# A change to a kernel

A Trainium2 kernel in raw Bass. Each change is traced through the code before it is run; then its result is given, and at the end why.

## The kernel

This version passes the check below. Parts that the changes do not touch are left out, as marked.

~~~python
from contextlib import ExitStack
import concourse.bass as bass
from concourse import mybir
F32 = mybir.dt.float32
BF16 = mybir.dt.bfloat16
F16 = mybir.dt.float16
I32 = mybir.dt.int32
U32 = mybir.dt.uint32
U16 = mybir.dt.uint16
ALU = mybir.AluOpType
ACT = mybir.ActivationFunctionType
AX = mybir.AxisListType
P = 128
# ... lines 14 to 18 left out
class Handoff:
    def __init__(self, ready, freed, slots, first=0):
        self.ready, self.freed, self.slots, self.first = ready, freed, slots, first
    def after(self, jobs):
        assert jobs % 2 == 0
        return Handoff(self.ready, self.freed, self.slots, self.first + jobs)
    def wait_free(self, pe, q):
        if q >= self.slots:
            p = self.first + q - self.slots
# ... lines 28 to 39 left out
        self.eng, self.sem, self.n = eng, sem, 0
# ... lines 41 to 44 left out
    def wait(self, but=0):
        if self.n > but:
            self.eng.wait_ge(self.sem, self.n - but)
def gps_layer(nc, x, src, dst, norm_g, norm_b, W1, a_src1, a_dst1, b1, W2, a_src2, a_dst2, b2, Wu, bu,
              w_qkv, w_proj, b_proj, router_w, w_gate, w_up, w_down, ws_gate, ws_up, ws_down, sg_w, sg_b,
              out):
    N, D = x.shape
    KD = D // P
    NT = 10
    T = N // NT
# ... lines 55 to 59 left out
    G = -(-N // DG)
# ... lines 61 to 66 left out
    NE = router_w.shape[1]
    HS = ws_gate.shape[1]
    NTM = (2 * N + NE * (P - 1)) // P
    assert T * NT == N and T * EC == E and T <= P and G <= 512 and NTM % 2 == 1
    NG = [(i * G, min(G, N - i * G)) for i in range(DG)]
    with ExitStack() as ctx:
        def sem(name):
            return ctx.enter_context(nc.semaphore(name))
        arena = ctx.enter_context(nc.sbuf_tensor("arena", [P, ARENA], F32))
        ps = [ctx.enter_context(nc.psum_tensor(f"bank{i}", [P, 512], F32)) for i in range(8)]
        def words(off, n, dt=F32):
            v = arena[:, off:off + n]
            return v if dt == F32 else v.bitcast(dt)
# ... lines 80 to 96 left out
        iota = small(G)
# ... lines 98 to 122 left out
        F0 = B0 + NT * D
        C0 = F0 + 4 * 193 * NT
        D0 = C0 + KD * N
        E0 = D0 + KD * N
# ... lines 127 to 133 left out
        mixed_dram = scratch("mixed_rows", [N, D], F32)
        xg_dram = scratch("expert_in", [NTM * P, D], F32)
        yg_dram = scratch("expert_out", [NTM * P, D], F32)
# ... lines 137 to 148 left out
        s_cnt = sem("bucket_counts")
        s_chunks = sem("bucket_chunks")
        s_starts = sem("bucket_starts")
        s_startrow = sem("start_row")
        s_cmp = sem("chunk_cmp")
        s_bk = sem("chunk_bucket")
# ... lines 155 to 171 left out
        rescale = words(B0, N).rearrange("p (t m) -> p t m", t=NT)
        var2 = words(B0 + N, NT)
        std2 = words(B0 + N + NT, NT)
        rstd2 = words(B0 + N + 2 * NT, NT)
        avec = words(F0 + 4 * C1, 2 * D)
        xnT = words(C0, KD * N).rearrange("p (k n) -> p k n", k=KD)
        xmT = words(D0, KD * N).rearrange("p (k n) -> p k n", k=KD)
        w1x = words(E0, 776 * KD).rearrange("p (k h n) -> p k h n", k=KD, h=2)
        h1 = words(F0, 772 * NT).rearrange("p (t h c) -> p t h c", t=NT, h=H1)
        ttr_junk = words(F0, 4 * C1).rearrange("p (b c) -> p b c", b=4)
# ... lines 182 to 206 left out
        rank_tmp = words(F0 - 1120, 960).rearrange("p (i c b) -> p i c b", i=2, c=16)
        rank = words(F0 - 160, EC)
# ... lines 209 to 228 left out
        assert m <= F0 - 1120, (m, F0)
        wq = words(E0, D * KD).rearrange("p (k n) -> p k n", k=KD)
        mixT = words(D0, KD * N).rearrange("p (k n) -> p k n", k=KD)
# ... lines 232 to 279 left out
        assert m <= F0
        m = C0
        mask = words(m, NT * N // 2, BF16).rearrange("p (t n) -> p t n", t=NT)
        m += NT * N // 2
        NPT = 3
        out1T_at = m
        ptile = words(m, NPT * N).rearrange("p (b n) -> p b n", b=NPT)
        m += NPT * N
        ubuf = words(m, 2 * N).rearrange("p (b n) -> p b n", b=2)
        m += 2 * N
        tbuf = words(m, 2 * N).rearrange("p (b n) -> p b n", b=2)
        m += 2 * N
        rowbuf = words(m, 3 * N).rearrange("p (b n) -> p b n", b=3)
        m += 3 * N
        diags = words(m, 2 * N).rearrange("p (b n) -> p b n", b=2)
        m += 2 * N
        junk = words(m, N, BF16).rearrange("p (b n) -> p b n", b=2)
        m += N
# ... lines 298 to 304 left out
        out1T = words(out1T_at, KD * N).rearrange("p (k n) -> p k n", k=KD)
        assert KD * N <= 9 * N
        h2 = words(F0, NT * H2 * (C2 + 1)).rearrange("p (t h c) -> p t h c", t=NT, h=H2)
        m = F0 + NT * H2 * (C2 + 1)
        out2 = words(m, NT * H2 * C2).rearrange("p (t h c) -> p t h c", t=NT, h=H2)
        m += NT * H2 * C2
        out2T = words(m, H2 * N).rearrange("p (h n) -> p h n", h=H2)
        m += H2 * N
        wub = [words(A0 + CW16 + NT * D, D), words(m, D)]
        assert m + D <= C0 and A0 + CW16 + NT * D + D <= F0
# ... lines 315 to 338 left out
        row_order = []
        for first, H in ((0, H1), (H1, H2)):
            row_order.append(("s", first))
            for n in range(first, first + H):
                row_order += [("a", n), ("b", n)] + [("s", n + 1)] * (n + 1 < first + H)
        def row_no(kind, n):
            return row_order.index((kind, n))
        s_b2 = sem("b2_in")
        s_res = [sem(f"residual_in{i}") for i in range(2)]
        s_fin = sem("gnn_psum")
# ... lines 349 to 363 stand in the diff
        m += 2 * KS * T
        assert m <= 36004, m
        m = 36004
        xgb = words(m, 2 * D).rearrange("p (b n) -> p b n", b=2)
        m += 2 * D
        xgT = words(m, 2 * D).rearrange("p (b k n) -> p b k n", b=2, k=KD)
# ... lines 370 to 375 stand in the diff
        m = WB[1] + 3 * KD * D
        gs = words(m, 2 * D).rearrange("p (b n) -> p b n", b=2)
        m += 2 * D
        hh = words(m, 2 * D).rearrange("p (b n) -> p b n", b=2)
        m += 2 * D
        hT = words(m, 2 * D).rearrange("p (b k n) -> p b k n", b=2, k=KD)
        m += 2 * D
        yb = words(m, 2 * D).rearrange("p (b n) -> p b n", b=2)
        m += 2 * D
        assert m <= 36004, m
# ... lines 386 to 394 left out
        lg = route(NT * 9).rearrange("p (t e) -> p t e", t=NT)
# ... lines 396 to 398 left out
        oh = route(2 * NT * NE).rearrange("p (k t e) -> p k t e", k=2, t=NT)
        picked = route(NT * NE, BF16).rearrange("p (t e) -> p t e", t=NT)
        ex = route(NT * NE).rearrange("p (t e) -> p t e", t=NT)
        ex2 = route(NT * 2).rearrange("p (t k) -> p t k", t=NT)
        esum = route(NT)
        erec = route(NT)
        pk = route(NT * 2).rearrange("p (t k) -> p t k", t=NT)
        psum2 = route(NT)
        prec = route(NT)
        gate = route(NT * 2).rearrange("p (t k) -> p t k", t=NT)
        alpha = route(NT)
        oma = route(NT)
        sgb = route(1)
        slotf = route(2 * NT).rearrange("p (k t) -> p k t", k=2)
        sloti = route(2 * NT, I32).rearrange("p (k t) -> p k t", k=2)
        slt_tmp = route(2 * NT * NE).rearrange("p (k t e) -> p k t e", k=2, t=NT)
        ecnt_i = route(2, I32)
        ech_b = route(2, BF16)
        estart = route(NE, BF16)
        eend = route(1)
        ecmp = route(NTM, BF16)
        etile_i = route(NTM, I32)
        eused_i = route(NE, I32)
        block = ctx.enter_context(nc.Block())
        tp, dv, sc, pl = nc.tensor, nc.vector, nc.scalar, nc.gpsimd
        rowsplit = [(0, T // 5 * 5 - 5), (T - 5, 5)]
        def rows_dma(q, to, frm, s):
            for a, n in rowsplit:
                q.dma_start(to[a:a + n], frm[a:a + n]).then_inc(s, 16)
# ... lines 428 to 434 stand in the diff
        s_sloti = sem("row_slots")
        s_rows = sem("rows_scattered")
        s_exin = sem("softmax_in")
        s_exout = sem("softmax_exp")
        s_sgp = sem("shared_gate_psum")
        s_sup = sem("shared_up_psum")
        s_ssil = sem("shared_silu")
        s_sh = sem("shared_h")
        s_shT = sem("shared_hT_psum")
# ... lines 444 to 465 left out
        def over_tiles(eng, tile):
            tile(0, 0)
            tile(1, 1)
            with eng.Fori(1, NTM // 2 - 1) as i:
                tile(2 * i, 0)
                tile(2 * i + 1, 1)
            for j in range(NTM - 3, NTM):
                tile(j, j % 2)
        def first_two(j):
            return isinstance(j, int) and j < 2
        def use(j, b):
            return (j - b) // 2 + 1 if isinstance(j, int) else None
        def wait_use(eng, s, j, b, each, ago=0):
            if isinstance(j, int):
                eng.wait_ge(s, each * ((j - b) // 2 + 1 - ago))
            else:
# ... lines 482 to 500 stand in the diff
            load_expert(1)
            for e in range(2, NE):
                through = sp.value_load(eused_i[0:1, e - 1:e], min_val=1, max_val=NTM + 1)
                sp.wait_ge(s_y, through)
                load_expert(e)
            for t in range(NT):
                sp.wait_ge(s_comb, 2 * (t + 1))
                rows_dma(sp, out_rows[:, t], x2[0:T, t], s_fout)
            sp.wait_ge(s_fout, 32 * NT)
        def ffn_pool(pool):
# ... lines 511 to 516 left out
            pool.wait_ge(s_sloti, 1)
            pool.wait_ge(s_zero, 16 * NTM)
            pool.wait_ge(s_xf, NT)
            for t in range(NT):
                for k in range(2):
                    pl.indirect_dma_start(xg_dram[:, :], bass.IndirectOffsetOnAxis(ap=sloti[0:T, k, t:t + 1], axis=0),
                                          xf[0:T, t], None).then_inc(s_rows, 16)
            for e in range(NE):
                expert_ready(e)
            pool.wait_ge(s_yout[0], 16 * (NTM // 2 + 1))
            pool.wait_ge(s_yout[1], 16 * (NTM // 2))
            for q in range(2 * NT):
                if q >= NGB:
                    pool.wait_ge(s_comb, q - NGB + 1)
                pl.indirect_dma_start(gath[0:T, q % NGB], None, yg_dram[:, :],
                                      bass.IndirectOffsetOnAxis(ap=sloti[0:T, q % 2, q // 2:q // 2 + 1], axis=0))\
                    .then_inc(s_gath[q % NGB], 16)
        def ffn_pe(pe):
            pe.wait_ge(s_fin_taken, 2 * NT)
            for t in range(NT):
                pe.wait_ge(s_xf, t + 1)
                for hf in range(2):
                    q = 2 * t + hf
                    FT.wait_free(pe, q)
                    for i in range(3):
                        k = 3 * hf + i
                        ins = tp.transpose(ps[q % 4][:, i * T:(i + 1) * T], xf[0:T, t, k * P:(k + 1) * P], ident[0:T, 0:T])
# ... lines 544 to 575 stand in the diff
                        pe.wait_ge(s_sout, 2 * (t - 1) + hf + 1)
                    for k in range(KS):
# ... lines 578 to 583 stand in the diff
                ins = tp.matmul(ps[6][0:NE, 0:1], picked[0:T, t, :], ones_b[0:T, 0:1], start=(t == 0), stop=(t == NT - 1))
            ins.then_inc(s_cnt, 1)
            shared_up(1)
            pe.wait_ge(s_chunks, 2)
            tp.matmul(ps[6][0:1, 8:8 + NE], ech_b[0:NE, 0:1], tri[0:NE, 0:NE], start=True, stop=True)
            tp.matmul(ps[6][0:NE, 16:17], triinc[0:NE, 0:NE], ech_b[0:NE, 0:1], start=True, stop=True).then_inc(s_starts, 1)
            pe.wait_ge(s_startrow, 2)
            o = ps[5][0:T, 0:NT * NE].rearrange("p (t e) -> p t e", t=NT)
            tp.matmul(o, tri[0:T, 0:T], picked[0:T], start=True, stop=False)
            for t in range(NT - 1):
                n = NT - 1 - t
                tp.matmul(o[:, t + 1:NT], ones_b[0:T, 0:T], picked[0:T, t:t + 1].to_broadcast([T, n, NE]),
                          start=False, stop=False)
            tp.matmul(o, ones_b[0:1, 0:T], estart[0:1, 0:NE].unsqueeze(1).to_broadcast([1, NT, NE]),
# ... lines 598 to 610 stand in the diff
                for i in range(2):
                    if not first_two(j):
                        pe.wait_ge(s_hTs, 2 * j - 3 + i)
                    for k in range(3):
                        ins = tp.transpose(ps[6 + i][:, k * P:(k + 1) * P], xgb[:, b, (3 * i + k) * P:(3 * i + k + 1) * P], ident)
                        if isinstance(j, int) and j == 0 and i == 0 and k == 0:
                            ins.then_inc(s_y, 1)
                    ins.then_inc(s_xt, 1)
            def tile(j, b):
                last = isinstance(j, int) and j == NTM - 1
                e = pe.value_load(etile_i[0:1, bass.ds(j, 1)], min_val=0, max_val=NE - 1)
                at = (1 - (e & 1)) * (WB[0] - WB[1]) + WB[1]
# ... lines 623 to 669 left out
                pe.wait_ge(s_hTs, 2 * j + 2)
                ins = down(range(3, KD))
                ins.then_inc(s_y, 1)
            x_transposes(0, 0)
            over_tiles(pe, tile)
        def ffn_act(act):
            act.wait_ge(s_stats, 3)
            sc.activation(std[0:T], mv[0:T, :, 1], ACT.Sqrt, bias=epst[0:T]).then_inc(s_std, 1)
            for t in range(NT):
                q = 2 * t
# ... lines 680 to 707 stand in the diff
                for i in range(2):
                    act.wait_ge(s_xt, 2 * j + 1 + i)
                    sc.activation(xgT[:, b, 3 * i:3 * i + 3].rearrange("p k n -> p (k n)"), ps[6 + i][:, 0:384],
                                  ACT.Copy).then_inc(s_xTs, 1)
            def tile(j, b):
                last = isinstance(j, int) and j == NTM - 1
                if not (isinstance(j, int) and j + 2 >= NTM):
                    load_x(j + 2, b)
                for i in range(2):
                    act.wait_ge(s_g, 2 * j + 1 + i)
                    sc.activation(gs[:, b, i * 384:(i + 1) * 384], ps[i][:, 0:384], ACT.Silu).then_inc(s_silu, 1)
# ... lines 719 to 723 left out
                sc.activation(yb[:, b, 0:384], ps[4][:, 0:384], ACT.Copy).then_inc(s_ya, 1)
# ... lines 725 to 732 left out
        def ffn_dve(dve, step, mean_var):
            stt = dv.scalar_tensor_tensor
            mean_var().then_inc(s_stats, 1)
            dve.wait_ge(s_std, 3)
            step(dv.reciprocal(rstd[0:T], std[0:T]))
            step.wait()
            for t in range(NT):
                dv.tensor_scalar(xf[0:T, t], x2[0:T, t], mv[0:T, t, 0:1], rstd[0:T, t:t + 1], ALU.subtract, ALU.mult)\
                    .then_inc(s_xf, 1)
            for t in range(NT):
                q = 2 * t + 1
# ... lines 744 to 753 stand in the diff
            for t in range(NT):
                step(dv.max_index(ix8[0:T, t], mx8[0:T, t], lg[0:T, t, 0:NE]))
            step.wait()
            step(dv.tensor_copy(ixf[0:T], ix8[0:T, :, 0:2].rearrange("p t k -> p k t")))
            step.wait()
            for k in range(2):
                step(dv.tensor_tensor(oh[0:T, k], iota[0:T, 0:NE].unsqueeze(1).to_broadcast([T, NT, NE]),
                                      ixf[0:T, k].unsqueeze(2).to_broadcast([T, NT, NE]), ALU.is_equal))
            step.wait()
            dv.tensor_tensor(picked[0:T], oh[0:T, 0], oh[0:T, 1], ALU.add).then_inc(s_picked, 1)
# ... lines 764 to 826 stand in the diff
                    dve.wait_ge(s_up, 2 * j + 1 + i)
                    dv.tensor_tensor(hh[:, b, i * 384:(i + 1) * 384], ps[2 + i][:, 0:384], gs[:, b, i * 384:(i + 1) * 384],
                                     ALU.mult).then_inc(s_h, 1)
                    dve.wait_ge(s_ht, 2 * j + 1 + i)
                    dv.tensor_copy(hT[:, b, 3 * i:3 * i + 3].rearrange("p k n -> p (k n)"), ps[6 + i][:, 0:384]).then_inc(s_hTs, 1)
                dve.wait_ge(s_y, j + 2)
                if not first_two(j):
                    wait_use(dve, s_yout[b], j, b, 16, ago=1)
                dv.tensor_copy(yb[:, b, 384:768], ps[5][:, 0:384]).then_inc(s_yd, 1)
            over_tiles(dve, tile)
            step.wait()
            dve.wait_ge(s_sout, 2 * NT)
            for q in range(2 * NT):
# ... lines 840 to 843 left out
                stt(out=x2[0:T, t], in0=gath[0:T, q % NGB], scalar=gate[0:T, t, k:k + 1], in1=x2[0:T, t],
                    op0=ALU.mult, op1=ALU.add).then_inc(s_comb, 1)
        @block.sync
        def _(sp):
# ... lines 848 to 860 left out
            sp.wait_ge(s_bk, 1)
# ... lines 862 to 865 left out
            def load_wout(hf):
                for i, w in enumerate((Wu[0:D], w_proj)):
# ... lines 868 to 896 left out
        def _(pool):
# ... lines 898 to 906 left out
            step(pl.iota(iota_i, pattern=[[1, G]], base=0, channel_multiplier=0))
# ... lines 908 to 910 left out
            pl.affine_select(out=tri, in_=tri, compare_op=ALU.is_ge, fill=0.0, base=-1,
                             pattern=[[1, P]], channel_multiplier=-1).then_inc(s_const, 1)
            pl.affine_select(out=triinc, in_=triinc, compare_op=ALU.is_ge, fill=0.0, base=0,
                             pattern=[[1, P]], channel_multiplier=-1).then_inc(s_const, 1)
            pl.affine_select(out=later, in_=later, compare_op=ALU.is_ge, fill=0.0, base=-1,
                             pattern=[[1, EC]], channel_multiplier=-1).then_inc(s_const, 1)
            pl.tensor_copy(iota, iota_i).then_inc(s_const, 1)
# ... lines 918 to 926 left out
            for t in range(NT):
                pool.wait_ge(s_res[t % 2], 64 * (t // 2 + 1))
                pl.tensor_tensor(mixin[0:T, t], mixin[0:T, t], xin[0:T, t % 2], ALU.add).then_inc(s_resadd, 1)
            ffn_pool(pool)
        @block.tensor
        def _(pe):
# ... lines 933 to 943 left out
            def edge_counts():
                pe.wait_ge(s_br, 1)
                tp.matmul(ps[4][0:NBK, 32:33], tot0[:, :], ones_b[:, 0:1], start=True, stop=False)
                tp.matmul(ps[4][0:NBK, 32:33], tot1[0:EC1, :], ones_b[0:EC1, 0:1], start=False, stop=True).then_inc(s_cnt, 1)
            def edge_starts():
                pe.wait_ge(s_chunks, 1)
                tp.matmul(ps[5][0:1, 0:NBK], chb.bitcast(BF16)[0:NBK, 0:1], tri[0:NBK, 0:NBK], start=True, stop=True)
                tp.matmul(ps[5][0:NBK, 32:33], triinc[0:NBK, 0:NBK], chb.bitcast(BF16)[0:NBK, 0:1],
                          start=True, stop=True).then_inc(s_starts, 1)
            def edge_rank(j):
                if j == 0:
                    pe.wait_ge(s_startrow, 1)
# ... lines 956 to 964 left out
                tp.matmul(o, ones_b[0:1, 0:T], startrow[0:1, 0:NBK].unsqueeze(1).to_broadcast([1, RC, NBK]),
                          start=False, stop=True).then_inc(s_rank, 1)
            def chunk_buckets():
                pe.wait_ge(s_cmp, 1)
                tp.matmul(ps[4][0:1, 64:64 + NCH], ones_b[0:NBK, 0:1], cmpb[0:NBK, 0:NCH], start=True, stop=True).then_inc(s_bk, 1)
# ... lines 970 to 1047 left out
            for s, (mb, i) in enumerate(steps):
# ... lines 1049 to 1165 left out
        def _(act):
            def take_xT(which):
                for t in range(NT):
                    q = (which * NT + t) * 2
                    XT.wait_filled(act, q)
                    if which == 0:
                        XT.taken(sc.activation(xnT[:, 0:3, t * T:(t + 1) * T],
                                               ps[q % 4][:, 0:3 * T].rearrange("p (k n) -> p k n", k=3), ACT.Copy), q)
                    else:
                        for i in range(3):
                            ins = sc.activation(xmT[:, i, t * T:(t + 1) * T], ps[q % 4][:, i * T:(i + 1) * T],
# ... lines 1177 to 1183 left out
            for j in range(NTM):
                act.dma_start(xg_dram[j * P:(j + 1) * P], zeros).then_inc(s_zero, 16)
            act.wait_ge(s_stats, 1)
            sc.activation(std[0:T], mv[0:T, :, 1], ACT.Sqrt, bias=epst[0:T]).then_inc(s_std, 1)
            act.wait_ge(s_stats, 2)
            sc.activation(std2[0:T], var2[0:T], ACT.Sqrt, bias=epst[0:T]).then_inc(s_std, 1)
# ... lines 1190 to 1192 left out
            def take_h1(q):
                t = q // 2
                HH.wait_filled(act, q)
                sc.activation(h1[0:T, t, 0:2, 0:C1], ps[q % 4][0:T, 0:384].rearrange("p (h c) -> p h c", h=2), ACT.Copy)
                HH.taken(sc.activation(s1[0:T, t, 0].rearrange("p s a -> p (s a)"), ps[q % 4][0:T, 384:388], ACT.Copy), q)
# ... lines 1198 to 1200 left out
            for t in range(NT):
                for hf in range(2):
# ... lines 1203 to 1205 left out
                    sc.activation(ebuf[0:T, hf, 0:384], ps[hf][0:T, 0:384], ACT.Exp)
                    sc.activation(rbuf[0:T, hf, 0:384], ps[hf][0:T, 0:384], ACT.Relu).then_inc(s_kexp, 1)
            for s in range(KD * DG):
# ... lines 1209 to 1213 left out
                sc.activation(ebuf[:, s % 2, 0:n], ps[s % 2][:, 0:n], ACT.Exp)
                sc.activation(rbuf[:, s % 2, 0:n], ps[s % 2][:, 0:n], ACT.Relu).then_inc(s_qexp, 1)
            for st in range(NT):
# ... lines 1217 to 1221 left out
                sc.activation(tbuf[0:T, st % 2], counts[0:T, st, 0:N], ACT.Copy).then_inc(s_cf, 1)
            def copy_row(kind, n):
                r = row_no(kind, n)
                for i in range(DG):
                    act.wait_ge(s_rowps, 3 * r + i + 1)
                    sc.activation(rowbuf[:, "sab".index(kind), NG[i][0]:NG[i][0] + NG[i][1]], ps[i][:, 0:NG[i][1]],
                                  ACT.Copy).then_inc(s_row, 1)
            def heads(H, first):
                copy_row("s", first)
                for n in range(first, first + H):
# ... lines 1232 to 1236 left out
                    def lower(st):
# ... lines 1238 to 1240 left out
                        sc.activation(ubuf[0:T, j % 2], rowbuf[0:T, 2], ACT.Identity, bias=s02[0:T, n % 2, st:st + 1]).then_inc(s_u, 1)
# ... lines 1242 to 1244 left out
                    for st in range(NT):
# ... lines 1246 to 1249 left out
                        sc.activation(tbuf[0:T, j % 2], tbuf[0:T, j % 2], ACT.Exp).then_inc(s_e, 1)
            heads(H1, 0)
            for t in range(NT):
                q = 2 * t
                OT.wait_filled(act, q)
                for i in range(3):
                    ins = sc.activation(out1T[:, i, t * T:(t + 1) * T], ps[q % 4][:, i * T:(i + 1) * T],
                                        ACT.Identity, bias=b1col[:, i:i + 1])
                OT.taken(ins, q)
            for t in range(0, NT, 2):
                H2H.wait_filled(act, t)
                sc.activation(h2[0:T, t, :, 0:C2], ps[t % 4][0:T, 0:192].rearrange("p (h c) -> p h c", h=2), ACT.Copy)
                H2H.taken(sc.activation(s2[0:T, t].rearrange("p s a -> p (s a)"), ps[t % 4][0:T, 192:196], ACT.Copy), t)
            heads(H2, H1)
            for t in range(0, NT, 2):
                O2.wait_filled(act, t)
                act.wait_ge(s_b2, 16)
                for h in range(H2):
                    ins = sc.activation(out2T[0:C2, h, t * T:(t + 1) * T], ps[t % 4][0:C2, h * T:(h + 1) * T],
# ... lines 1269 to 1272 left out
        def _(dve):
# ... lines 1274 to 1280 left out
            step(dv.tensor_scalar(st_f[0:T], src_f[0:T], float(T), None, ALU.is_ge))
            step(dv.tensor_scalar(dg_f[0:T], dst_f[0:T], float(G), None, ALU.is_ge))
            for k in range(2, NT):
                step.wait()
                step(stt(out=st_f[0:T], in0=src_f[0:T], scalar=float(k * T), in1=st_f[0:T], op0=ALU.is_ge, op1=ALU.add))
            for k in range(2, DG):
                step.wait()
                step(stt(out=dg_f[0:T], in0=dst_f[0:T], scalar=float(k * G), in1=dg_f[0:T], op0=ALU.is_ge, op1=ALU.add))
            step.wait()
            step(stt(out=src_f[0:T], in0=st_f[0:T], scalar=-float(T), in1=src_f[0:T], op0=ALU.mult, op1=ALU.add))
            step(stt(out=dst_f[0:T], in0=dg_f[0:T], scalar=-float(G), in1=dst_f[0:T], op0=ALU.mult, op1=ALU.add))
            step(stt(out=st_f[0:T], in0=st_f[0:T], scalar=float(DG), in1=dg_f[0:T], op0=ALU.mult, op1=ALU.add))
            step.wait()
            step(stt(out=src_f[0:T], in0=src_f[0:T], scalar=float(SRS), in1=dst_f[0:T], op0=ALU.mult, op1=ALU.add))
            step.wait()
            dv.tensor_copy(edge_v[0:T], src_f[0:T])
            dv.tensor_tensor(onehot[0:T], iota[0:T, 0:NBK].unsqueeze(1).to_broadcast([T, EC, NBK]),
                             st_f[0:T].unsqueeze(2).to_broadcast([T, EC, NBK]), ALU.is_equal).then_inc(s_oh, 1)
# ... lines 1299 to 1313 left out
            step(dv.reciprocal(rstd[0:T], std[0:T]))
            step.wait()
            step(dv.tensor_tensor(var2[0:T], mv[0:T, :, 1], rstd[0:T], ALU.mult))
            step.wait()
            dv.tensor_tensor(var2[0:T], var2[0:T], rstd[0:T], ALU.mult).then_inc(s_stats, 1)
            for t in range(NT):
                dv.tensor_scalar(xs[0:T, t], xs[0:T, t], mv[0:T, t, 0:1], rstd[0:T, t:t + 1], ALU.subtract, ALU.mult)\
                    .then_inc(s_xn, 1)
            dve.wait_ge(s_std, 2)
            step(dv.reciprocal(rstd2[0:T], std2[0:T]))
            step.wait()
            dv.tensor_tensor(rescale[0:T], ident[0:T, 0:T].unsqueeze(1).to_broadcast([T, NT, T]),
                             rstd2[0:T].unsqueeze(2).to_broadcast([T, NT, T]), ALU.mult).then_inc(s_xn, 1)
# ... lines 1327 to 1332 left out
            for t in range(NT):
                q = (NT + t) * 2 + 1
                XT.wait_filled(dve, q)
                for i in range(3):
                    ins = dv.tensor_scalar(xmT[:, 3 + i, t * T:(t + 1) * T], ps[q % 4][:, i * T:(i + 1) * T],
                                           gcol[:, 3 + i:4 + i], bcol[:, 3 + i:4 + i], ALU.mult, ALU.add)
# ... lines 1339 to 1341 left out
            for k in range(KD):
                for h in range(H1):
                    for s in range(2):
                        step.wait(but=3)
                        ins = dv.tensor_tensor_reduce(ttr_junk[:, (2 * h + s) % 4], w1x[:, k, h // 2, (h % 2) * C1:(h % 2 + 1) * C1],
                                                      avec[:, s * D + h * C1:s * D + (h + 1) * C1], 1.0, 0.0,
                                                      ALU.mult, ALU.add, w1x[:, k, h // 2, 384 + 2 * s + h % 2:385 + 2 * s + h % 2])
# ... lines 1349 to 1351 left out
            def edge_totals():
# ... lines 1353 to 1356 left out
                dv.tensor_tensor(base0, tot0.unsqueeze(1).to_broadcast([P, EC, NBK]),
                                 later.unsqueeze(2).to_broadcast([P, EC, NBK]), ALU.mult)
                dv.tensor_tensor(base1[0:EC1], tot1[0:EC1].unsqueeze(1).to_broadcast([EC1, EC1, NBK]),
                                 tri[0:EC1, 0:EC1].unsqueeze(2).to_broadcast([EC1, EC1, NBK]), ALU.mult).then_inc(s_br, 1)
            def bucket_chunks():
                dve.wait_ge(s_cnt, 1)
                chi = chb.bitcast(I32)
                step(dv.tensor_scalar(chi[0:NBK, 1:2], ps[4][0:NBK, 32:33], float(P - 1), None, ALU.add))
                step.wait()
                step(dv.tensor_scalar(chi[0:NBK, 2:3], chi[0:NBK, 1:2], 7, None, ALU.arith_shift_right))
                step.wait()
                dv.tensor_copy(chb.bitcast(BF16)[0:NBK, 0:1], chi[0:NBK, 2:3]).then_inc(s_chunks, 1)
            def bucket_starts():
                dve.wait_ge(s_starts, 1)
                dv.tensor_scalar(startrow[0:1, 0:NBK], ps[5][0:1, 0:NBK], float(P), None, ALU.mult).then_inc(s_startrow, 1)
                step(dv.tensor_copy(junk8[0:NBK, 0:1], ps[5][0:NBK, 32:33]))
                step.wait()
                dv.tensor_scalar(cmpb[0:NBK, 0:NCH], iota[0:NBK, 0:NCH], junk8[0:NBK, 0:1], None, ALU.is_ge).then_inc(s_cmp, 1)
            def edge_rank(j):
# ... lines 1376 to 1378 left out
                ins = dv.tensor_tensor(rank_tmp[0:T, j % 2], ps[6 + j % 2][0:T, 0:RC * NBK].rearrange("p (c b) -> p c b", c=RC),
                                       onehot[0:T, cs, :], ALU.mult)
                ins.then_inc(s_rankfree, 1)
                dve.wait_ge(s_rankfree, j + 1)
                step(dv.tensor_reduce(rank[0:T, cs], rank_tmp[0:T, j % 2], AX.X, ALU.add))
            def edge_slots():
# ... lines 1385 to 1388 left out
                step(dv.tensor_scalar(dst_i.bitcast(I32)[0:T], slot_i[0:T], 7, None, ALU.arith_shift_right))
                step.wait()
                stt(out=slot_i[0:T], in0=src_i.bitcast(I32)[0:T], scalar=float(NCH), in1=dst_i.bitcast(I32)[0:T],
                    op0=ALU.mult, op1=ALU.add).then_inc(s_slot, 1)
                dve.wait_ge(s_bk, 1)
                dv.tensor_scalar(offs_i[0:1], ps[4][0:1, 64:64 + NCH], float(NBK - 1), float(G), ALU.min, ALU.mult).then_inc(s_offs, 1)
# ... lines 1395 to 1417 left out
            for t in range(NT):
                for hf in range(2):
# ... lines 1420 to 1422 left out
                    stt(out=kbuf[0:T, t % 2, hf * 384:(hf + 1) * 384], in0=ebuf[0:T, hf, 0:384], scalar=1.0,
                        in1=rbuf[0:T, hf, 0:384], op0=ALU.min, op1=ALU.add).then_inc(s_kfeat, 1)
# ... lines 1425 to 1429 left out
            step(dv.tensor_tensor(biasb, biasb, bias2, ALU.add))
# ... lines 1431 to 1435 left out
            for b in range(2):
                acc = ps[4 + b][:, 0:387].rearrange("p (k n) -> p k n", k=3)
                for hd in range(2):
                    r = slice(64 * hd, 64 * hd + 64)
                    dv.tensor_copy(kvb[r, 3 * b:3 * b + 3, 64 * hd:64 * hd + 64], acc[r, :, 64 * hd:64 * hd + 64])
                    ins = dv.tensor_copy(ksb[r, 3 * b:3 * b + 3, 64 * hd:64 * hd + 64],
                                         acc[r, :, 128:129].to_broadcast([64, 3, 64]))
            ins.then_inc(s_kvblk, 1)
            def mix_out(s):
# ... lines 1445 to 1449 left out
                step(dv.reciprocal(dbuf[:, 0:n], ps[6 + s % 2][:, 0:n]))
                step.wait()
                dv.tensor_tensor(mixT[:, mb, n0:n0 + n], ps[2 + s % 2][:, 0:n], dbuf[:, 0:n], ALU.mult).then_inc(s_mixT, 1)
# ... lines 1453 to 1456 left out
            step(dv.tensor_scalar(vtmp, vtab, 9, None, ALU.arith_shift_right))
# ... lines 1458 to 1472 left out
            def count_pair(i):
                for j in range(2 * i, min(2 * i + 2, NCH)):
# ... lines 1475 to 1479 left out
                    dv.tensor_tensor(o, o, ps[4 + j % 2][0:T, 0:G], ALU.add).then_inc(s_acc, 1)
# ... lines 1481 to 1485 left out
            for s in range(KD * DG):
# ... lines 1487 to 1490 left out
                stt(out=qbuf[:, s % 2, 0:n], in0=ebuf[:, s % 2, 0:n], scalar=1.0, in1=rbuf[:, s % 2, 0:n],
                    op0=ALU.min, op1=ALU.add).then_inc(s_qfeat, 1)
# ... lines 1493 to 1498 left out
            for q in range(2 * NT):
# ... lines 1500 to 1506 left out
                dv.tensor_tensor(mrow[0:T, q % 2], ps[q % 2][0:T, 0:384],
                                 biasb[0:T, hf * 384:(hf + 1) * 384], ALU.add).then_inc(s_mixrow, 1)
# ... lines 1509 to 1511 left out
            for st in range(NT):
                dve.wait_ge(s_mskT, st + 1)
                for i, (a, n) in enumerate([(0, 4), (4, 4), (8, 2)]):
                    dv.tensor_scalar(mask[0:T, a:a + n, st * T:(st + 1) * T],
                                     ps[(st % 2) * 4 + i][0:T, 0:n * T].rearrange("p (d m) -> p d m", d=n), 0.0, MASKED,
                                     ALU.is_equal, ALU.mult).then_inc(s_mask, 1)
            dve.wait_ge(s_mask, 3 * NT)
            dve.wait_ge(s_w2, 48)
            for k in range(KD):
                for h in range(H2):
                    for s in range(2):
                        step.wait(but=3)
                        ins = dv.tensor_tensor_reduce(junk[:, s, h * C2:(h + 1) * C2], w2x[:, k, h * C2:(h + 1) * C2],
                                                      avec2[:, s * 192 + h * C2:s * 192 + (h + 1) * C2], 1.0, 0.0,
                                                      ALU.mult, ALU.add, w2x[:, k, 192 + 2 * s + h:193 + 2 * s + h])
# ... lines 1527 to 1530 left out
            def heads(H, C, first, score, dest):
                def diag(kind, n, col):
# ... lines 1533 to 1535 left out
                    dv.tensor_tensor(diags[0:T, r % 2].rearrange("p (t m) -> p t m", t=NT),
                                     ident[0:T, 0:T].unsqueeze(1).to_broadcast([T, NT, T]),
                                     col.unsqueeze(2).to_broadcast([T, NT, T]), ALU.mult).then_inc(s_diag, 1)
                def largest(n, dt):
# ... lines 1540 to 1542 left out
                    step(dv.tensor_tensor_reduce(junk[0:T, dt % 2], mask[0:T, dt], rowbuf[0:T, 0], 1.0, -3.0e38,
                                                 ALU.add, ALU.max, smax[0:T, dt:dt + 1]))
                def dst_rows(n):
                    ssrc, sdst = score(n - first)
                    step.wait()
                    step(dv.tensor_tensor(zt[0:T], smax[0:T], sdst, ALU.add))
                    step(dv.tensor_scalar(s02[0:T, n % 2], ssrc, SLOPE, None, ALU.mult))
                    step.wait()
                    step(stt(out=mt[0:T], in0=zt[0:T], scalar=SLOPE, in1=zt[0:T], op0=ALU.mult, op1=ALU.max))
# ... lines 1552 to 1554 left out
                    step(stt(out=brow[0:T], in0=sdst, scalar=SLOPE, in1=mt[0:T], op0=ALU.mult, op1=ALU.subtract))
# ... lines 1556 to 1558 left out
                def rows_out(n):
# ... lines 1560 to 1565 left out
                    for b in range(NT // 2):
                        step(dv.reciprocal(rec[0:T, 2 * b:2 * b + 2],
                                           ps[3 + b][0:T, 0:2 * (C + 1)].rearrange("p (d c) -> p d c", d=2)[:, :, C]))
                    step.wait()
                    for dt in range(NT):
                        dv.tensor_scalar(dest(n - first, dt), ps[3 + dt // 2][0:T, (dt % 2) * (C + 1):(dt % 2) * (C + 1) + C],
                                         rec[0:T, dt:dt + 1], None, ALU.mult).then_inc(s_hout, 1)
                def weigh(n, st):
# ... lines 1574 to 1577 left out
                    stt(out=ptile[0:T, j % NPT], in0=tbuf[0:T, j % 2], scalar=1.0, in1=counts[0:T, st, 0:N],
                        op0=ALU.min, op1=ALU.mult).then_inc(s_pt, 1)
# ... lines 1580 to 1582 left out
                for n in range(first, first + H):
# ... lines 1584 to 1590 left out
                    for st in range(NT):
# ... lines 1592 to 1597 left out
                        stt(out=tbuf[0:T, j % 2], in0=rowbuf[0:T, 1], scalar=ssrc[:, st:st + 1], in1=ubuf[0:T, j % 2],
                            op0=ALU.add, op1=ALU.max).then_inc(s_t, 1)
# ... lines 1600 to 1607 left out
            for t in range(NT):
                q = 2 * t + 1
                OT.wait_filled(dve, q)
                for i in range(3):
                    ins = dv.tensor_scalar(out1T[:, 3 + i, t * T:(t + 1) * T], ps[q % 4][:, i * T:(i + 1) * T],
                                           b1col[:, 3 + i:4 + i], None, ALU.add)
# ... lines 1614 to 1622 left out
            for t in range(1, NT, 2):
                O2.wait_filled(dve, t)
                for h in range(H2):
                    ins = dv.tensor_scalar(out2T[0:C2, h, t * T:(t + 1) * T], ps[t % 4][0:C2, h * T:(h + 1) * T],
                                           b2col[0:C2, h:h + 1], None, ALU.add)
                O2.taken(ins, t)
            for t in range(NT):
# ... lines 1630 to 1632 left out
                for hf in range(2):
                    q = 2 * t + hf
                    dve.wait_ge(s_fin, q + 1)
                    dv.tensor_tensor(x2[0:T, t, hf * 384:(hf + 1) * 384], ps[q % 2][0:T, 0:384],
                                     mixin[0:T, t, hf * 384:(hf + 1) * 384], ALU.add).then_inc(s_fin_taken, 1)
# ... lines 1638 to 1645 left out
def kernel(**inputs):
# ... lines 1647 to 1656 left out
    for i, (shape, dtype) in enumerate(_OUTS):
# ... lines 1658 to 1663 left out
~~~

## The check

Each version is built for the chip and then run in the instruction-level simulator with its race detector on. The run must end, and the outputs must be finite and agree with the reference within bounds. A version can fail by a data race, a semaphore race, a deadlock, NaN or inf, wrong values, a read of memory that it has not written, or a refusal by the build. The simulator fills memory that was never written with NaN and refuses most reads of bytes that still belong to an earlier tile.

## Change 1, to the kernel above

~~~diff
--- before.py
+++ after.py
@@ -349,15 +349,14 @@
         s_resadd = sem("residual_added")
         xf = words(B0, NT * D).rearrange("p (t d) -> p t d", t=NT)
         xfT = words(F0, KD * N).rearrange("p (k n) -> p k n", k=KD)
-        wsgu = words(F0 + KD * N, KD * 2 * HS).rearrange("p (k n) -> p k n", k=KD)
-        m = F0 + KD * N + KD * 2 * HS
+        HG = HS + NE + 1
+        wsg = words(F0 + KD * N, KD * HG).rearrange("p (k n) -> p k n", k=KD)
+        m = F0 + KD * N + KD * HG
+        wsu = words(m, KD * HS).rearrange("p (k n) -> p k n", k=KD)
+        m += KD * HS
         KS = HS // P
         wsd = words(m, KS * D).rearrange("p (k n) -> p k n", k=KS)
         m += KS * D
-        rwx = words(m, KD * 9).rearrange("p (k n) -> p k n", k=KD)
-        m += KD * 9
-        sg_s = words(m, 2 * HS).rearrange("p (b n) -> p b n", b=2)
-        m += 2 * HS
         sg_h = words(m, 2 * HS).rearrange("p (b n) -> p b n", b=2)
         m += 2 * HS
         sg_hT = words(m, 2 * KS * T).rearrange("p (b k n) -> p b k n", b=2, k=KS)
@@ -370,6 +369,7 @@
         m += 2 * D
         WB = [ARENA - 3 * KD * D, B0]
         assert m <= WB[0], (m, WB)
+        sg_s = words(WB[0] + 2 * KD * D, NT * HS).rearrange("p (t n) -> p t n", t=NT)
         ew = [[words(w + i * KD * D, KD * D).rearrange("p (k n) -> p k n", k=KD) for i in range(3)] for w in WB]
         def expert_cols(i, at, k, c, n):
             return arena[:, bass.ds(at + ((i * KD + k) * D + c), n)]
@@ -428,7 +428,7 @@
         s_ws = sem("shared_weights_in")
         s_sgb = sem("sg_bias_in")
         s_xf = sem("xf_ready")
-        s_lg = sem("logits_psum")
+        s_lg = sem("logits_copied")
         s_picked = sem("picked")
         s_epre = sem("slot_psum")
         s_et = sem("tile_expert")
@@ -482,19 +482,21 @@
                 eng.wait_ge(s, (j - b) * (each // 2) + each * (1 - ago))
         def ffn_sync(sp):
             sp.wait_ge(s_hout, NT * (H1 + H2))
-            sp.dma_start(rwx[:, :, 0:NE], router_w.rearrange("(k p) n -> p k n", p=P)).then_inc(s_ws, 16)
-            sp.dma_start(rwx[:, :, NE:NE + 1], sg_w.rearrange("(k p) n -> p k n", p=P),
+            sp.dma_start(wsg[:, :, HS:HS + NE], router_w.rearrange("(k p) n -> p k n", p=P)).then_inc(s_ws, 16)
+            sp.dma_start(wsg[:, :, HS + NE:HG], sg_w.rearrange("(k p) n -> p k n", p=P),
                          allow_slow_non_contiguous=True).then_inc(s_ws, 16)
-            sp.dma_start(wsgu[:, :, 0:HS], ws_gate.rearrange("(k p) n -> p k n", p=P)).then_inc(s_ws, 16)
-            sp.dma_start(wsgu[:, :, HS:2 * HS], ws_up.rearrange("(k p) n -> p k n", p=P)).then_inc(s_ws, 16)
+            sp.dma_start(wsg[:, :, 0:HS], ws_gate.rearrange("(k p) n -> p k n", p=P)).then_inc(s_ws, 16)
+            sp.dma_start(wsu, ws_up.rearrange("(k p) n -> p k n", p=P)).then_inc(s_ws, 16)
             sp.dma_start(wsd[:, :, :], ws_down.rearrange("(k p) n -> p k n", p=P)).then_inc(s_ws, 16)
             sp.wait_ge(s_zero, 16 * NTM)
             sp.dma_start(sgb[0:T], sg_b.partition_broadcast(T)).then_inc(s_sgb, 16)
-            def load_expert(e):
-                for i, w in enumerate((w_gate, w_up, w_down)):
+            def load_expert(e, lo=0, hi=3):
+                for i, w in list(enumerate((w_gate, w_up, w_down)))[lo:hi]:
                     sp.dma_start(ew[e % 2][i], w[e].rearrange("(k p) n -> p k n", p=P)).then_inc(s_ew[e % 2][i], 16)
             sp.wait_ge(s_fin_taken, 2 * NT)
-            load_expert(0)
+            load_expert(0, 0, 2)
+            sp.wait_ge(s_sh, NT)
+            load_expert(0, 2, 3)
             sp.wait_ge(s_rows, 16 * 2 * NT)
             sp.wait_ge(s_sdn, 2 * NT)
             sp.wait_ge(s_et, 1)
@@ -544,32 +546,28 @@
                     FT.filled(ins)
             FT.wait_all_taken(pe, 2 * NT)
             pe.wait_ge(s_ws, 80)
-            for t in range(NT):
+            def shared_gate(t):
+                if t >= 2:
+                    pe.wait_ge(s_lg, t - 1)
                 for k in range(KD):
-                    ins = tp.matmul(ps[4][0:T, 9 * t:9 * t + 9], xfT[:, k, t * T:(t + 1) * T], rwx[:, k, :],
-                                    start=(k == 0), stop=(k == KD - 1))
-            ins.then_inc(s_lg, 1)
-            def shared_up(t):
-                b = 2 * (t % 2)
-                if t >= 2:
-                    pe.wait_ge(s_ssil, t - 1)
-                for k in range(KD):
-                    ins = tp.matmul(ps[b][0:T, 0:HS], xfT[:, k, t * T:(t + 1) * T], wsgu[:, k, 0:HS],
+                    ins = tp.matmul(ps[t % 2][0:T, 0:HG], xfT[:, k, t * T:(t + 1) * T], wsg[:, k, :],
                                     start=(k == 0), stop=(k == KD - 1))
                 ins.then_inc(s_sgp, 1)
+            def shared_up(t):
                 if t >= 2:
                     pe.wait_ge(s_sh, t - 1)
                 for k in range(KD):
-                    ins = tp.matmul(ps[b + 1][0:T, 0:HS], xfT[:, k, t * T:(t + 1) * T], wsgu[:, k, HS:2 * HS],
+                    ins = tp.matmul(ps[2 + t % 2][0:T, 0:HS], xfT[:, k, t * T:(t + 1) * T], wsu[:, k, :],
                                     start=(k == 0), stop=(k == KD - 1))
                 ins.then_inc(s_sup, 1)
-            def shared_down(t):
+            def shared_turn(t):
                 pe.wait_ge(s_sh, t + 1)
                 if t >= 2:
                     pe.wait_ge(s_shTs, t - 1)
                 for k in range(KS):
                     ins = tp.transpose(ps[4 + t % 2][:, k * T:(k + 1) * T], sg_h[0:T, t % 2, k * P:(k + 1) * P], ident[0:T, 0:T])
                 ins.then_inc(s_shT, 1)
+            def shared_down(t):
                 pe.wait_ge(s_shTs, t + 1)
                 for hf in range(2):
                     if t >= 1:
@@ -578,6 +576,8 @@
                         ins = tp.matmul(ps[6 + hf][0:T, 0:384], sg_hT[:, t % 2, k, :], wsd[:, k, hf * 384:(hf + 1) * 384],
                                         start=(k == 0), stop=(k == KS - 1))
                     ins.then_inc(s_sdn, 1)
+            for t in range(NT):
+                shared_gate(t)
             shared_up(0)
             pe.wait_ge(s_picked, 1)
             for t in range(NT):
@@ -598,13 +598,18 @@
                       start=False, stop=True).then_inc(s_epre, 1)
             pe.wait_ge(s_cmp, 2)
             tp.matmul(ps[7][0:1, 0:NTM], ones_b[0:NE, 0:1], ecmp[0:NE, 0:NTM], start=True, stop=True).then_inc(s_bk, 1)
+            shared_up(2)
+            shared_turn(0)
             pe.wait_ge(s_et, 1)
             pe.wait_ge(s_sloti, 1)
-            shared_down(0)
-            for t in range(2, NT):
+            for t in range(3, NT):
                 shared_up(t)
-                shared_down(t - 1)
-            shared_down(NT - 1)
+                shared_turn(t - 2)
+                shared_down(t - 3)
+            for t in range(NT, NT + 3):
+                if t - 2 < NT:
+                    shared_turn(t - 2)
+                shared_down(t - 3)
             pe.wait_ge(s_sout, 2 * NT)
             def x_transposes(j, b):
                 wait_use(pe, s_xg[b], j, b, 16)
@@ -680,28 +685,19 @@
                 FT.wait_filled(act, q)
                 FT.taken(sc.activation(xfT[:, 0:3, t * T:(t + 1) * T],
                                        ps[q % 4][:, 0:3 * T].rearrange("p (k n) -> p k n", k=3), ACT.Copy), q)
+            for t in range(NT):
+                act.wait_ge(s_sgp, t + 1)
+                sc.activation(sg_s[0:T, t], ps[t % 2][0:T, 0:HS], ACT.Silu).then_inc(s_ssil, 1)
             act.wait_ge(s_exin, 1)
             sc.activation(ex[0:T], ex[0:T], ACT.Exp)
             sc.activation(ex2[0:T], ex2[0:T], ACT.Exp).then_inc(s_exout, 1)
             act.wait_ge(s_sgb, 16)
             sc.activation(alpha[0:T], lg[0:T, :, NE], ACT.Sigmoid, bias=sgb[0:T]).then_inc(s_exout, 1)
-            def shared_silu(t):
-                act.wait_ge(s_sgp, t + 1)
-                if t >= 2:
-                    act.wait_ge(s_sh, t - 1)
-                sc.activation(sg_s[0:T, t % 2], ps[2 * (t % 2)][0:T, 0:HS], ACT.Silu).then_inc(s_ssil, 1)
-            def shared_hT(t):
+            for t in range(NT):
                 act.wait_ge(s_shT, t + 1)
                 if t >= 2:
                     act.wait_ge(s_sdn, 2 * (t - 1))
                 sc.activation(sg_hT[:, t % 2].rearrange("p k n -> p (k n)"), ps[4 + t % 2][:, 0:KS * T], ACT.Copy).then_inc(s_shTs, 1)
-            shared_silu(0)
-            shared_silu(1)
-            shared_hT(0)
-            for t in range(2, NT):
-                shared_silu(t)
-                shared_hT(t - 1)
-            shared_hT(NT - 1)
             def load_x(j, b):
                 act.dma_start(xgb[:, b], xg_dram[bass.ds(j * P, P)]).then_inc(s_xg[b], 16)
             def take_x(j, b):
@@ -744,10 +740,11 @@
                 FT.wait_filled(dve, q)
                 FT.taken(dv.tensor_copy(xfT[:, 3:6, t * T:(t + 1) * T],
                                         ps[q % 4][:, 0:3 * T].rearrange("p (k n) -> p k n", k=3)), q)
-            dve.wait_ge(s_lg, 1)
             dve.wait_ge(s_zero, 16 * NTM)
-            step(dv.tensor_copy(lg[0:T], ps[4][0:T, 0:9 * NT].rearrange("p (t e) -> p t e", t=NT)))
-            step.wait()
+            for t in range(NT):
+                dve.wait_ge(s_ssil, t + 1)
+                dv.tensor_copy(lg[0:T, t], ps[t % 2][0:T, HS:HG]).then_inc(s_lg, 1)
+            dve.wait_ge(s_lg, NT)
             for t in range(NT):
                 step(dv.max(mx8[0:T, t], lg[0:T, t, 0:NE]))
             step.wait()
@@ -764,63 +761,64 @@
             m0 = mx8[0:T, :, 0:1]
             step(dv.tensor_tensor(ex[0:T], lg[0:T, :, 0:NE], m0.to_broadcast([T, NT, NE]), ALU.subtract))
             dv.tensor_tensor(ex2[0:T], mx8[0:T, :, 0:2], m0.to_broadcast([T, NT, 2]), ALU.subtract).then_inc(s_exin, 1)
-            dve.wait_ge(s_cnt, 2)
-            step(dv.tensor_scalar(ecnt_i[0:NE, 0:1], ps[6][0:NE, 0:1], float(P - 1), None, ALU.add))
-            step.wait()
-            step(dv.tensor_scalar(ecnt_i[0:NE, 1:2], ecnt_i[0:NE, 0:1], 7, None, ALU.arith_shift_right))
-            step.wait()
-            dv.tensor_copy(ech_b[0:NE, 0:1], ecnt_i[0:NE, 1:2]).then_inc(s_chunks, 1)
-            dve.wait_ge(s_starts, 2)
-            dv.tensor_scalar(estart[0:1], ps[6][0:1, 8:8 + NE], float(P), None, ALU.mult).then_inc(s_startrow, 1)
-            step(dv.tensor_copy(eend[0:NE], ps[6][0:NE, 16:17]))
-            step.wait()
-            dv.tensor_scalar(ecmp[0:NE, 0:NTM], iota[0:NE, 0:NTM], eend[0:NE], None, ALU.is_ge).then_inc(s_cmp, 1)
-            dve.wait_ge(s_epre, 1)
-            slots = ps[5][0:T, 0:NT * NE].rearrange("p (t e) -> p t e", t=NT)
-            for k in range(2):
-                step(dv.tensor_tensor(slt_tmp[0:T, k], slots, oh[0:T, k], ALU.mult))
-            step.wait()
-            step(dv.tensor_reduce(slotf[0:T], slt_tmp[0:T], AX.X, ALU.add))
-            step.wait()
-            dv.tensor_copy(sloti[0:T], slotf[0:T]).then_inc(s_sloti, 1)
-            dve.wait_ge(s_bk, 2)
-            step(dv.tensor_scalar(eused_i[0:1], ps[6][0:1, 8:8 + NE], 1.0, None, ALU.add))
-            step.wait()
-            dv.tensor_scalar(etile_i[0:1], ps[7][0:1, 0:NTM], float(NE - 1), None, ALU.min).then_inc(s_et, 1)
-            dve.wait_ge(s_exout, 2)
-            step(dv.tensor_reduce(esum[0:T], ex[0:T], AX.X, ALU.add))
-            step.wait()
-            step(dv.reciprocal(erec[0:T], esum[0:T]))
-            step.wait()
-            step(dv.tensor_tensor(pk[0:T], ex2[0:T], erec[0:T].unsqueeze(2).to_broadcast([T, NT, 2]), ALU.mult))
-            step.wait()
-            step(dv.tensor_reduce(psum2[0:T], pk[0:T], AX.X, ALU.add))
-            step.wait()
-            step(dv.reciprocal(prec[0:T], psum2[0:T]))
-            step(dv.tensor_scalar(oma[0:T], alpha[0:T], -1.0, 1.0, ALU.mult, ALU.add))
-            step.wait()
-            step(dv.tensor_tensor(prec[0:T], prec[0:T], oma[0:T], ALU.mult))
-            step.wait()
-            step(dv.tensor_tensor(gate[0:T], pk[0:T], prec[0:T].unsqueeze(2).to_broadcast([T, NT, 2]), ALU.mult))
             def shared_h(t):
                 dve.wait_ge(s_ssil, t + 1)
                 dve.wait_ge(s_sup, t + 1)
                 if t >= 2:
                     dve.wait_ge(s_shT, t - 1)
-                dv.tensor_tensor(sg_h[0:T, t % 2], ps[2 * (t % 2) + 1][0:T, 0:HS], sg_s[0:T, t % 2], ALU.mult).then_inc(s_sh, 1)
+                dv.tensor_tensor(sg_h[0:T, t % 2], ps[2 + t % 2][0:T, 0:HS], sg_s[0:T, t], ALU.mult).then_inc(s_sh, 1)
             def shared_out(t):
                 for hf in range(2):
                     dve.wait_ge(s_sdn, 2 * t + hf + 1)
                     cols = x2[0:T, t, hf * 384:(hf + 1) * 384]
                     stt(out=cols, in0=ps[6 + hf][0:T, 0:384], scalar=alpha[0:T, t:t + 1], in1=cols,
                         op0=ALU.mult, op1=ALU.add).then_inc(s_sout, 1)
+            dve.wait_ge(s_cnt, 2)
+            step(dv.tensor_scalar(ecnt_i[0:NE, 0:1], ps[6][0:NE, 0:1], float(P - 1), None, ALU.add))
+            step.wait()
+            step(dv.tensor_scalar(ecnt_i[0:NE, 1:2], ecnt_i[0:NE, 0:1], 7, None, ALU.arith_shift_right))
+            step.wait()
+            dv.tensor_copy(ech_b[0:NE, 0:1], ecnt_i[0:NE, 1:2]).then_inc(s_chunks, 1)
+            dve.wait_ge(s_starts, 2)
+            dv.tensor_scalar(estart[0:1], ps[6][0:1, 8:8 + NE], float(P), None, ALU.mult).then_inc(s_startrow, 1)
+            step(dv.tensor_copy(eend[0:NE], ps[6][0:NE, 16:17]))
+            step.wait()
+            dv.tensor_scalar(ecmp[0:NE, 0:NTM], iota[0:NE, 0:NTM], eend[0:NE], None, ALU.is_ge).then_inc(s_cmp, 1)
+            dve.wait_ge(s_epre, 1)
+            slots = ps[5][0:T, 0:NT * NE].rearrange("p (t e) -> p t e", t=NT)
+            for k in range(2):
+                step(dv.tensor_tensor(slt_tmp[0:T, k], slots, oh[0:T, k], ALU.mult))
+            step.wait()
+            step(dv.tensor_reduce(slotf[0:T], slt_tmp[0:T], AX.X, ALU.add))
+            step.wait()
+            dv.tensor_copy(sloti[0:T], slotf[0:T]).then_inc(s_sloti, 1)
             shared_h(0)
             shared_h(1)
-            shared_out(0)
-            for t in range(2, NT):
+            dve.wait_ge(s_bk, 2)
+            step(dv.tensor_scalar(eused_i[0:1], ps[6][0:1, 8:8 + NE], 1.0, None, ALU.add))
+            step.wait()
+            dv.tensor_scalar(etile_i[0:1], ps[7][0:1, 0:NTM], float(NE - 1), None, ALU.min).then_inc(s_et, 1)
+            dve.wait_ge(s_exout, 2)
+            step(dv.tensor_reduce(esum[0:T], ex[0:T], AX.X, ALU.add))
+            step.wait()
+            step(dv.reciprocal(erec[0:T], esum[0:T]))
+            step.wait()
+            step(dv.tensor_tensor(pk[0:T], ex2[0:T], erec[0:T].unsqueeze(2).to_broadcast([T, NT, 2]), ALU.mult))
+            step.wait()
+            step(dv.tensor_reduce(psum2[0:T], pk[0:T], AX.X, ALU.add))
+            step.wait()
+            step(dv.reciprocal(prec[0:T], psum2[0:T]))
+            step(dv.tensor_scalar(oma[0:T], alpha[0:T], -1.0, 1.0, ALU.mult, ALU.add))
+            step.wait()
+            step(dv.tensor_tensor(prec[0:T], prec[0:T], oma[0:T], ALU.mult))
+            step.wait()
+            step(dv.tensor_tensor(gate[0:T], pk[0:T], prec[0:T].unsqueeze(2).to_broadcast([T, NT, 2]), ALU.mult))
+            shared_h(2)
+            for t in range(3, NT):
                 shared_h(t)
-                shared_out(t - 1)
-            shared_out(NT - 1)
+                shared_out(t - 3)
+            for t in range(NT - 3, NT):
+                shared_out(t)
             def tile(j, b):
                 for i in range(2):
                     dve.wait_ge(s_silu, 2 * j + 1 + i)
~~~

### Trace

1. The hunks, in order.
- Layout: `wsgu`, `rwx` and the two-slot `sg_s` go; `wsg` (KD x HG, HG = HS+NE+1) and `wsu` (KD x HS) arrive.
- `sg_s` becomes NT slots at `WB[0] + 2*KD*D`.
- `s_lg` is renamed and now counts copies.
- `ffn_sync`: new DMA targets; `load_expert(0)` is split, its third matrix after `s_sh >= NT`.
- PE: `shared_gate` on banks 0/1, `shared_up` on 2/3, `shared_turn` on 4/5, `shared_down` on 6/7, with a deeper pipeline.
- ACT: all Silus come before the softmax, then the hT copies.
- DVE: ten `lg` copies; `shared_h(0..1)` moves ahead of the `s_bk` wait, and `shared_h(2)` follows the gates; outputs lag by three.

2. Space. The old run after `xfT` was 2·KD·HS + KS·D + 9·KD + 2·HS + 2·HS + 2·KS·T. The new one is KD·(HS+9) + KD·HS + KS·D + 2·HS + 2·KS·T, smaller by 2·HS, given NE = 8 from the nine-column `lg`. The assertion against 36004 therefore still holds. `wsg` and `wsu` stay inside the range that the old weights took after `s_hout`.

3. Do HG and the new `sg_s` fit? The line giving HS its value is an input shape, not printed. HG must be at most 512, since the Trainium skill's PSUM page limits a matmul output to one 2 KiB bank of 512 fp32. `sg_s` needs NT·HS <= KD·D, because WB[0] ends at ARENA with three matrices. With D = 768 (two halves of 384), KD·D = 4608. HS is a multiple of 128: 384 gives HG = 393 and `sg_s` = 3840 words, and both fit. HS = 512 would give 521 and 5120, and both would fail. The printed lines do not settle HS, so a residual risk remains here.

4. Does `sg_s` collide with the third matrix of expert 0? ACT writes `sg_s[0:T, t]` and increments `s_ssil`. DVE `shared_h(t)` waits `s_ssil >= t+1`, reads it, and increments `s_sh`. SP waits `s_sh >= NT` before `load_expert(0, 2, 3)`. The tenth `s_sh` increment follows all reads, so the overwrite is ordered. Matrices 0 and 1 lie below `sg_s`, at `WB[0]` and `WB[0] + KD*D`, so their early load is harmless.

5. Who held the `sg_s` bytes before? The old `load_expert(0)` wrote there after `s_fin_taken >= 2*NT`. ACT's first Silu waits `s_sgp >= 1`, and PE reaches that only after `pe.wait_ge(s_fin_taken, 2*NT)`. Another gate stood before the old load: `s_zero`. Could the DMA source `zeros` lie under `sg_s`? ACT does not wait for it. DVE waits `s_zero` before writing `lg`, and SP waits it before `sgb`, both from `route`, which points at `zeros` sharing the route area. The allocation of `zeros` is left out, so this is not fully closed.

6. Weights. Five DMAs at 16 make 80, and `pe.wait_ge(s_ws, 80)` is kept. Columns 0:HS, HS:HS+NE and HS+NE:HG cover every column of `wsg` read as `wsg[:, k, :]`. `wsu` is loaded whole.

7. Banks 0/1. gate(0) and gate(1) follow `FT.wait_all_taken`. ACT reads columns 0:HS, then increments `s_ssil`. DVE waits `s_ssil >= t+1` before reading HS:HG, so the two readers never meet on one bank; the skill's PSUM page says that even two reads collide. gate(2) waits `s_lg >= 1`, which is the copy of tile 0; gate(9) waits 8, the copy of tile 7, the last user of bank 1. Each gate has its own start over one group covering all HG columns, so no second group's start clears another's bits.

8. Does the logits loop stall? PE gate(2) needs DVE copy 0, which needs Silu 0, which needs gate 0. ACT no longer waits on `s_sh`, as each tile has its own slot. `s_zero` comes from DMAs issued earlier by ACT. After the loop, `dve.wait_ge(s_lg, NT)` makes all ten copies visible to `dv.max`, replacing the removed `step.wait()`. ACT reads `lg` for alpha only after `s_exin`, which follows on DVE.

9. Routing stretch. PE issues up(0) on bank 2, counts on 6, up(1) on bank 3, starts on 6, slots on 5, tile experts on 7. Then up(2) waits `s_sh >= 1`. DVE reaches `shared_h(0)` after `s_epre`, which PE raised earlier; it needs `s_sup >= 1`, and `shared_h(1)` needs 2, both already issued. Neither depends on up(2), so no cycle forms. The `s_bk` matmul is ahead of up(2) on PE.

10. turn(0) waits `s_sh >= 1` and writes bank 4, idle since the logits left it. turn(1) writes bank 5 only after `pe.wait_ge(s_sloti, 1)`, so the DVE slot reads are complete. down(0) writes banks 6 and 7 after `s_et`; the `etile_i` write reads bank 7 and follows a `step.wait()` that covers the `eused_i` read of bank 6.

11. First pipeline trips. DVE `shared_h(2)` needs `s_ssil` 3, `s_sup` 3 and `s_shT` 1, supplied by Silu 2, up(2) and turn(0). At PE t=3: up(3) needs `s_sh` 2, turn(1) needs 2, down(0) needs `s_shTs` 1. DVE t=3: h(3) needs `s_sup` 4 and `s_shT` 2; out(0) needs `s_sdn` 1 and 2. PE t=4: up(4) needs `s_sh` 3 from h(2); turn(2) needs `s_shTs` 1; down(1) needs `s_sout` 1 and 2 from out(0). All suppliers precede.

12. Middle trip t=6. PE: up(6) needs `s_sh` 5 from h(4); turn(4) needs `s_sh` 5 and `s_shTs` 3; down(3) needs `s_shTs` 4 and `s_sout` up to 6. ACT copy 2 needs `s_sdn` 2, from down(0); copy 3 needs 4, from down(1), issued at t=4. DVE h(6) needs `s_shT` 5 from turn(4), ahead of down(3) on PE. out(2) at DVE t=5 has supplied `s_sout` 6.

13. Last trips. PE t=9: up(9), turn(7), down(6). DVE h(9) needs `s_sup` 10 and `s_shT` 8, then out(6). PE t=10: turn(8), down(7); t=11: turn(9), down(8); t=12: down(9), the guard skipping turn(10). DVE tail gives out(7), out(8), out(9). Totals are `s_sup` 10, `s_sh` 10, `s_shT` 10, `s_sdn` 20, `s_sout` 20, which meet the later waits.

14. Two-slot reuse. `sg_h[t%2]` is rewritten after `s_shT >= t-1`, meaning turn(t-2) has read it. `sg_hT[t%2]` is rewritten after `s_sdn >= 2*(t-1)`, meaning both halves of down(t-2). Banks 4/5 are refilled after `s_shTs >= t-1`, banks 2/3 after `s_sh >= t-1`, and banks 6/7 after the matching `s_sout`. Every wait names the prior user.

15. SP progress. `s_sh >= NT` comes before SP waits for `s_rows`, `s_sdn` and `s_et`. Reaching `s_sh` 10 needs only sgb and the weights from SP, both issued earlier. No expert weight is needed by the shared path, so SP does not block itself. alpha is read by `shared_out` after DVE's `s_exout` 2.

16. Weighing. No ordering fault was found. The riskiest new access is the `sg_s` overlay on expert 0's down matrix, closed by `sp.wait_ge(s_sh, NT)`. What remains open is the unprinted HS and the place of `zeros`. The forecast is that the version passes.

Verdict before the run: it passes the check (chance of passing: 88 in 100).

### Result

The version passed the check. It also gave the right result on a Trainium2 chip.

## Why change 1 passed

A near version failed with a data race:

~~~text
PsumBankConflict: PSUM bank conflict (core 0): Activation READ(bank0) and the earlier DVE READ(bank0) both use PSUM bank 0, partitions 0-31, and nothing orders them: the earlier instruction is DVE instruction #1536 and engine Activation is only synchronized with DVE instructions through #1535.
Prior Instruction I-13172 : DVE TensorCopy wait:S[shared_gate_psum]>=1 out=[dt.float32@arena_set+256:[[52900, 125], [1, 9]]] in=[dt.float32@bank0_set+384:[[512, 125], [1, 9]]]  update:S[logits_copied]++1
[cut]
~~~

From that version to this one:

~~~diff
--- before.py
+++ after.py
@@ -549,5 +549,4 @@
             def shared_gate(t):
                 if t >= 2:
-                    pe.wait_ge(s_ssil, t - 1)
                     pe.wait_ge(s_lg, t - 1)
                 for k in range(KD):
@@ -744,5 +743,5 @@
             dve.wait_ge(s_zero, 16 * NTM)
             for t in range(NT):
-                dve.wait_ge(s_sgp, t + 1)
+                dve.wait_ge(s_ssil, t + 1)
                 dv.tensor_copy(lg[0:T, t], ps[t % 2][0:T, HS:HG]).then_inc(s_lg, 1)
             dve.wait_ge(s_lg, NT)
~~~

The weakest place is banks 0 and 1. Each `shared_gate(t)` group leaves both the gate columns, which Activation reads for Silu, and nine logit columns, which DVE copies, in `ps[t % 2]`. The two engines read disjoint columns of one bank.

The rule comes from the Trainium skill's PSUM page and from the message: two engines on the same bank and quadrant collide, two reads included.

In the near version DVE waited with `dve.wait_ge(s_sgp, t + 1)`, the same matmul signal that releases Activation, so nothing ordered the two reads. The message names this pair: a DVE TensorCopy waiting on `shared_gate_psum>=1`, reading nine columns at `bank0_set+384`, against an Activation read of bank 0, likely the Silu of tile 0.

Here `dve.wait_ge(s_ssil, t + 1)` makes the copy follow the Silu. Then `pe.wait_ge(s_lg, t - 1)` holds the refill until the copy is done. That single wait also covers the Silu, because copy t-2 itself waited for Silu t-2, so the removed `pe.wait_ge(s_ssil, t - 1)` is not needed. The next Silu on that bank follows that refill.

The other new overlay, `sg_s` under expert 0's down matrix, is closed by `sp.wait_ge(s_sh, NT)`.

The trace in hindsight. The forecast was right. Step 7 decided it: it named the read against read collision and the `s_ssil` wait that prevents it. 

Step 3 rested on an unprinted HS. The near version's message, with its offset 384 and nine columns, gives HS = 384, so HG = 393 fits in 512 and `sg_s` takes 3840 of 4608 words. Step 5 guessed from left-out lines where `zeros` lies; the passing run shows no conflict there. The deadlock counts of steps 11 to 13 recount correctly and the completed run agrees.

To carry over. When one matmul output is widened so that two engines read different columns of the same PSUM bank, check that one reader waits on the other reader's completion rather than on the matmul alone, and that the refill waits for the last reader.
